# Condition-mixed channel transform and ternary gated feed-forward with residual

A Trainium2 kernel in raw Bass, and a series of changes to it. Each change is traced through the code, then its result is given.

The kernel first streams `w_gate`, `w_up` and `w_down` through raw slots: ScalarE and VectorE sum absolute values, and VectorE derives a threshold from the mean and writes negated ternary f8 tiles into the four buffers of `msk`. TensorE transposes those tiles as bf16 pairs into `ps[4]` and `ps[5]`, and ScalarE's `copy_T` evacuates them into `wgT`, `wuT`, `wrT` and `wdT`. Tokens go in chunks of 512: TensorE forms the mixed input and the gate, up and down products, while VectorE multiplies gate by up and adds the scaled down product to the residual in `xr`. From chunk 2 a seven-product scheme uses combined weights staged in `wcomb` and `dcomb`. Explicit semaphores order every engine and DMA, with counts derived from tables such as `loads`, `on_act` and `order0`.

## The inputs

The reference program's inputs, by name, type and shape:

~~~text
x: float32 [64, 64, 1024]
cond_128: float32 [64, 128]
L0_cond_W0: float32 [128, 128]
L0_cond_b0: float32 [128]
L0_cond_W1: float32 [128, 128]
L0_cond_b1: float32 [128]
L0_cond_W2: float32 [128, 8]
L0_cond_b2: float32 [8]
L0_cond_weight: float32 [8, 64, 64, 1]
L0_cond_bias_k: float32 [8, 64]
L0_ffn_w_gate: float32 [2752, 1024]
L0_ffn_w_up: float32 [2752, 1024]
L0_ffn_w_down: float32 [1024, 2752]
~~~

## The kernel

This version passes the check below. Parts that the changes do not touch are left out, as marked.

~~~python
import concourse.bass as bass
from concourse import mybir
from contextlib import ExitStack
def adaln_ternary_ffn(nc: bass.Bass, x, cond, w0, b0, w1, b1, w2, b2, wk, bias_k, w_gate, w_up, w_down, out):
    f32, bf16, f16, f8, i32 = (mybir.dt.float32, mybir.dt.bfloat16, mybir.dt.float16,
                               mybir.dt.float8e4, mybir.dt.int32)
    ALU, ACT, AX = mybir.AluOpType, mybir.ActivationFunctionType, mybir.AxisListType
    P = 128
    B, C, H = x.shape
    F = w_gate.shape[0]
    NK = wk.shape[0]
    EPS = 1e-5
    TOK = 512
    NT = TOK // P
    NC = B * C // TOK
    BC = TOK // C
    KH = H // P
    FT = F // P
    FR = F - FT * P
    assert FR == 64 and C == 64
    GU = 2 * FT + 1
    UP = FT + 1
    HB = H // TOK
    DN = NT * HB
    OO = P // NK
    OG = C // OO
    CT = 1024
    DP = -(-F // CT)
    L1_LOG = 13
    PROD = 2.0 ** -15
    EXPONENT = 0x7F800000
    NG, ND = FT + 1, KH * DP
    NQ = 2 * NG + ND
    tiles = []
    for w, order in ((w_gate, range(NG)), (w_up, [FT, *range(FT)])):
        for f in order:
            rows = min(P, F - f * P)
            tiles.append((w[f * P:f * P + rows, :], rows, H))
    for r in range(KH):
        for m in range(DP):
            cols = min(CT, F - m * CT)
            tiles.append((w_down[r * P:(r + 1) * P, m * CT:m * CT + cols], P, cols))
    SLOTS = ([("xr", t) for t in range(4)] + [("raw", 0)], [("wd", i) for i in range(5)],
# ... lines 44 to 49 left out
    loads += [(NG + m, True, True, s) for m, s in zip([*range(4, 19), *range(4)], held)]
    loads += [(NG + m, False, True, s) for m, s in zip((19, 20, 21), held)]
    HOLD = 9
    loads += [(2 * NG + n, True, False, (base[1:] + wd[:3])[i % 7]) for i, n in enumerate(range(HOLD, ND))]
    last = yy + [base[4], base[3], base[1], base[2], base[0]]
    loads += [(2 * NG + n, True, True, s) for n, s in enumerate(last)]
    loads += [(2 * NG + n, False, True, last[(n - HOLD) % HOLD]) for n in range(HOLD, ND)]
    def hidden(n):
        return n if n < NG else (n - 1) % NG
    summed = [e for e, (n, s, _, _) in enumerate(loads) if s]
    q_load = {n: e for e, (n, _, q, _) in enumerate(loads) if q}
    assert len(summed) == NQ and sorted(q_load) == list(range(NQ))
    SUM_DVE = (0, 1, 7, 10, 17, 20)
    on_act = [i not in SUM_DVE if i < NG else i % 4 != 1 if i < 2 * NG else
              i % 3 != 1 if i < 2 * NG + 12 else i % 2 == 0 for i in range(NQ)]
    def sum_count(i):
        return on_act[i], sum(on_act[k] == on_act[i] for k in range(i + 1))
    NM = 4
    SCD = 3
    HALF = TOK // 2
    KQ = KH // 2
    NPR = FT // 2
    NS = NPR + 1
    RING = 3
    BLK = KQ * P
    PART = 7 * BLK
    FIRST = 2
    A11, A21, A12, A22, S1, S2, S3, S4 = range(8)
    GRP = NPR // 2
    NCB = 2 * NPR + 1 + NPR
    OPERAND = {"P1": A11, "P6": S2, "P5": S1, "P2": A12, "P7": S3, "P4": A22, "P3": S4}
    SLOT = {"P1": 0, "P2": 1, "P4": 2, "P5": 3, "P6": 4, "P7": 5, "P3": 6}
    QUADS = ("P1", 0), ("P1", 1), ("P5", 0), ("P6", 0), ("P6", 1), ("P5", 1), ("P7", 0), ("P7", 1)
    DOWN = (QUADS + (("P4", 0), ("P4", 1), ("P3", 0), ("P2", 0), ("P2", 1), ("P3", 1)),
            QUADS + (("D", 0), ("D", 1), ("P4", 0), ("P4", 1), ("P3", 0), ("P2", 0), ("P2", 1), ("P3", 1)))
    ND2 = len(DOWN[0]) + len(DOWN[1])
    CHAIN = {"P1": "B", "P6": "B", "P7": "B", "P4": "B", "P2": "B", "P5": "C", "P3": "C", "D": "D"}
    AFTER = {"P6": "P1", "P7": "P6", "P4": "P7", "P2": "P4", "P3": "P5"}
    OUT = {"P1": (0, 0), "P2": (0, 0), "P6": (0, 1), "P3": (0, 1), "P4": (2, 0), "P7": (2, 1), "P5": (2, 1), "D": (2, 1)}
    BLOCK = {"P1": 0, "P6": 1, "P5": 2, "P2": 3, "P7": 4, "P4": 5, "P3": 6}
    order0 = [("T", 0), ("T", 1)]
    nt, ns = 2, NG
    def extend(what, first, count):
        order0.extend((what, first + i) for i in range(count))
        return first + count
# ... lines 95 to 118 left out
    with ctx:
        def sb(name, shape, dt):
            return ctx.enter_context(nc.sbuf_tensor(name, shape, dt))
        def sem(name):
            return ctx.enter_context(nc.semaphore(name))
# ... lines 124 to 144 left out
        scl = bbc
        raw5 = sb("raw5", [P, CT], f32)
        msk = sb("msk", [P, NM, CT], f8)
        junk = msk[:, :, :].rearrange("p m n -> p (m n)").bitcast(bf16)
        identb = sb("identb", [P, P], bf16)
        onesb = sb("onesb", [P, P], bf16)
        ones = sb("ones", [P, P], f32)
        attT = sb("attT", [NK, B], f32)
        biask = sb("biask", [NK, C], f32)
        wsum = sb("wsum", [P, ND], f32)
        tot = sb("tot", [P, 3], f32)
        mean = sb("mean", [P, 3], f32)
        thr = sb("thr", [P, 3], f32)
        nthr = sb("nthr", [P, 3], f32)
        kk = sb("kk", [P, 3], f32)
        p2t = sb("p2t", [P, NT], f32)
        osc = sb("osc", [P, NT], f32)
        def slot(which, i):
            if which == "xr":
                return xr[:, i, :]
            if which == "raw":
                return raw5[:, :]
            if which == "prod":
                return prod[:, :, :].rearrange("p a n -> p (a n)")
            if which == "inter":
                return inter[:, 2 * i:2 * i + 2, :].rearrange("p a n -> p (a n)")
# ... lines 171 to 174 left out
        def raw(e):
            n, _, _, s = loads[e]
            return slot(*s)[0:tiles[n][1], 0:tiles[n][2]]
        def part(f, i):
            return inter[:, f, :].bitcast(f16)[:, i * TOK:(i + 1) * TOK]
        def early(n):
            return inter[:, n, :]
# ... lines 182 to 196 left out
        attd = inter[:, 4:6, :].rearrange("p h (o b) -> p h o b", b=B // 2)
        def agg_copy(copy, h, g, done):
            half = B // 4
            src = ps[g][:, :].rearrange("p (o t e) -> p o t e", o=OO, e=2)
            dst = aT[:, :, :].rearrange("p t (o g) -> p o t g", g=OG)
            for e in range(2):
                copy(dst[e * C:(e + 1) * C, :, h * half:(h + 1) * half, g],
                     src[e * C:(e + 1) * C, :, :, e]).then_inc(done, 1)
        def bias_row(c):
            return biasd[bass.ds(c * BC, BC), :].rearrange("b o -> (b o)").unsqueeze(0).broadcast_to([P, TOK])
        def block_diagonal(eng, c, h):
            return eng.tensor_copy(ablk[h * C:(h + 1) * C, :, h * C:(h + 1) * C],
                                   aT[h * C:(h + 1) * C, bass.ds(c * NT, NT), :]).then_inc(s_ablk, 1)
        ps = [ctx.enter_context(nc.psum_tensor(f"ps{i}", [P, TOK], f32)) for i in range(8)]
        GUB, DNB, YB = ps[0:4], ps[4:6], ps[6:8]
        PB, PC, PA, WRB = (ps[0], ps[1]), (ps[2], ps[3]), ps[4], ps[5]
        DBANK = ({"B": (ps[5], ps[4]), "C": (ps[0], ps[2])},
                 {"B": (ps[1], ps[4]), "C": (ps[3], ps[5]), "D": (ps[0], ps[2])})
        wcomb = nc.dram_tensor("wcomb", [NS, 2, P, PART // 4], f32).ap()
        dcomb = nc.dram_tensor("dcomb", [NPR, P, PART // 4], f32).ap()
        biasd = nc.dram_tensor("biasd", [B, C], f32).ap()
# ... lines 218 to 222 left out
        def ring(p, h, b, k):
            at = ((p % RING) * 2 + h) * PART + b * BLK + k * P
            return wg_flat[:, at:at + P]
        def stage(i):
            return (raw5[:, :].bitcast(f8), msk_flat)[i % 2][:, 0:PART]
        yp_hl = (yp[:, :, :, :].rearrange("p k i n -> p (k i n)"),
                 wu_flat[:, 0:4 * KH * TOK].bitcast(f16))
        def operand(i, s):
            return yp_hl[i].rearrange("p (s k n) -> p s k n", s=8, k=KQ)[:, s, :, :]
        def both_halves(i, k):
            s = A11 if k < KQ else A12
            return yp_hl[i].rearrange("p (s k n) -> p s k n", s=8, k=KQ)[:, s:s + 2, k % KQ, :]
        def quarter(s):
            if s == S1:
                return prod[:, :, :].rearrange("p a n -> p (a n)").rearrange("p (k n) -> p k n", k=KQ)
            s = {S2: A11, S3: A21, S4: A12}.get(s, s)
            k, t = (s // 2) * KQ, (s % 2) * HALF
            return ys[:, k:k + KQ, t:t + HALF]
# ... lines 241 to 245 left out
        PAIRW = PART * 2 // 4
# ... lines 247 to 249 left out
        def a_block(p, s):
            at = {A21: 0, A11: 1, A12: 2, A22: 3}[s] * HALF
            return blocks4[p % 2][:, at:at + HALF]
        def s_block(s):
            return sums[:, (s - S1) * HALF:(s - S1 + 1) * HALF]
        def pair_parts(p, i, first, count):
            at = (p % GRP) * PAIRW
            return it_flat[:, at:at + PAIRW].bitcast(f16)[:, (i * 7 + first) * HALF:(i * 7 + first + count) * HALF]
        def wd_block(p, b):
            at = (p % GRP) * PART + b * BLK
            return wd_flat[:, at:at + BLK]
        psb = [p[:, :].bitcast(bf16) for p in ps]
        ps8 = [p[:, :].bitcast(f8) for p in ps]
        def quantised(n):
            rows, cols = tiles[n][1:]
            src, buf = raw(q_load[n]), msk[0:rows, n % NM, :]
            both = cols // (2 * P) * 2 * P
            parts = [(src[:, 0:both].rearrange("p (i c) -> p i c", i=2),
                      buf[:, 0:both].rearrange("p (c i) -> p i c", i=2))]
            if cols > both:
                parts.append((src[:, both:cols], buf[:, both:2 * cols - both].rearrange("p (c i) -> p i c", i=2)[:, 0, :]))
            return parts
# ... lines 272 to 277 left out
        s_cv = sem("s_cv")
        s_ca = sem("s_ca")
        s_agg = sem("s_agg")
        s_aggv = sem("s_aggv")
        s_agg1 = sem("s_agg1")
        slots = sorted({s for _, _, _, s in loads})
        s_raw = {s: sem(f"s_raw_{s[0]}{s[1]}") for s in slots}
        s_sum_act = sem("s_sum_act")
        s_sum_dve = sem("s_sum_dve")
        s_tot = sem("s_tot")
        s_totm = sem("s_totm")
        s_mean = sem("s_mean")
        s_thr = sem("s_thr")
        s_gtv = sem("s_gtv")
        s_q = sem("s_q")
        s_t = sem("s_t")
        s_te = sem("s_te")
        s_x = sem("s_x")
        s_xr = sem("s_xr")
        s_ablk = sem("s_ablk")
        s_bb = sem("s_bb")
        s_bbv = sem("s_bbv")
        s_bst = sem("s_bst")
        s_bias = sem("s_bias")
        s_y = sem("s_y")
        s_yv = sem("s_yv")
# ... lines 304 to 361 left out
        def _(sp):
# ... lines 363 to 366 left out
                3: (s_cond3, ((biask[:, :], bias_k),
                              (wk_sb[:, :, 0, :], wk.rearrange("k (a g) i z -> (k a) g (i z)", g=OG)),
                              (wk_sb[:, :, 1, :], wk.rearrange("k (a g) i z -> (k a) g (i z)", g=OG))))}
            def load_x(c):
                sp.dma_start(xa[:, :, :], xt[bass.ds(c * NT, NT), :, :].rearrange("t p h -> p t h")).then_inc(s_x, 16)
            def store(c):
                for d in range(DN):
                    t, n = d // HB, d % HB
                    sp.wait_ge(s_o, DN * c + d + 1)
                    sp.dma_start(ot[c * NT + t, :, n * TOK:(n + 1) * TOK],
                                 xr[:, t, n * TOK:(n + 1) * TOK]).then_inc(s_st[t], 16)
            def load_bias(c):
                sp.dma_start(bbc[:, :], bias_row(c)).then_inc(s_bias, 16)
            last_in = {}
            for e, (n, _, _, s) in enumerate(loads):
                if e in small:
                    for dst, src in small[e][1]:
                        sp.dma_start(dst, src).then_inc(small[e][0], 16)
                if e == 4:
                    load_x(0)
                if s in last_in:
                    n0, _, quant, _ = loads[last_in[s]]
                    if quant:
                        sp.wait_ge(s_q, n0 + 1)
                    else:
                        act, count = sum_count(summed.index(last_in[s]))
# ... lines 393 to 400 left out
            load_x(1)
            sp.wait_ge(s_q, NQ)
            load_bias(1)
            store(0)
            def next_x(c):
                sp.wait_ge(s_xr, NT * c + NT)
                sp.wait_ge(s_y, KH * c + KH)
                load_x(c + 1)
                sp.wait_ge(s_ysc, KH * c + SCD)
                load_bias(c + 1)
            def ring_load(p):
                at = (p % RING) * 2 * PART
                if p < NPR:
                    dst = wg_flat[:, at:at + 2 * PART].bitcast(f32).rearrange("p (h n) -> p h n", h=2)
                    sp.dma_start(dst, wcomb[p].rearrange("h p n -> p h n")).then_inc(s_ring[p % RING], 16)
                else:
                    sp.dma_start(wg_flat[:, at:at + PART].bitcast(f32), wcomb[p, 0]).then_inc(s_ring[p % RING], 16)
            def next_pairs(c):
                for p, before in ((0, NPR - 1), (1, NPR), (2, NPR - 2)):
                    sp.wait_ge(s_m3, NS * (c - FIRST) + before + 1)
                    ring_load(p)
            def down_load(g):
                dst = wd_flat[:, 0:GRP * PART].bitcast(f32).rearrange("p (q n) -> p q n", q=GRP)
                sp.dma_start(dst, dcomb[g * GRP:(g + 1) * GRP].rearrange("q p n -> p q n")).then_inc(s_wd, 16)
            def pairs(c):
                for p in range(RING, NS):
                    sp.wait_ge(s_m3, NS * (c - FIRST) + p - RING + 1)
# ... lines 428 to 448 left out
            def chunk(c):
                next_x(c)
                pairs(c)
                next_pairs(c)
                store2(c)
                sp.wait_ge(s_dn, DN * FIRST + ND2 * (c - FIRST) + ND2)
                down_load(0)
# ... lines 456 to 462 left out
        def raw_arrived(eng, e):
            s = loads[e][3]
            eng.wait_ge(s_raw[s], 16 * sum(x[3] == s for x in loads[:e + 1]))
        @block.gpsimd
        def _(pool):
# ... lines 468 to 472 left out
            nc.gpsimd.memset(ablk[:, :, :], 0.0)
            pool.wait_ge(s_ident0, 2)
            for m in (ident, identb[:, :]):
                nc.gpsimd.affine_select(out=m, in_=m, compare_op=ALU.not_equal, fill=1.0, base=0,
                                        pattern=[[-1, P]], channel_multiplier=1).then_inc(s_ident, 1)
            def next_chunk(c):
                for h in range(2):
                    if h:
                        pool.wait_ge(s_ablk, 2 * c + 1)
                        pool.sem_inc(s_turn_pool, 1)
                    block_diagonal(nc.gpsimd, c, h)
            pool.wait_ge(s_scl, 1)
            for k in range(SCD, KH):
                nc.gpsimd.tensor_tensor(ys[:, k, :], ys[:, k, :], scl[:, :], ALU.mult).then_inc(s_yscp, 1)
            def chunk(c):
                pool.wait_ge(s_y, KH * c + KH)
                next_chunk(c + 1)
            pool.wait_ge(s_agg1, 2 * OG)
            chunk(0)
            chunk(1)
            for i in range(NCB):
                pool.wait_ge(s_comb, i + 1)
                dst = wcomb[i // 2, i % 2] if i <= 2 * NPR else dcomb[i - 2 * NPR - 1]
                nc.gpsimd.dma_start(dst, stage(i).bitcast(f32)).then_inc(s_wst[i % 2], 16)
            with pool.Fori(2, NC - 1) as c:
                chunk(c)
        @block.tensor
        def _(pe):
            def mm(o, l, r, start=True, stop=True):
                return nc.tensor.matmul(o, l, r, start=start, stop=stop)
# ... lines 503 to 520 left out
            def agg_w(h, g):
                if h:
                    pe.wait_ge(s_aggv, 2 * (g + 1))
                mm(ps[g][:, :], wk_sb[:, g, :, :].rearrange("p d i -> p (d i)"),
                   attd[:, h, :, :].rearrange("p o b -> p (o b)")).then_inc(s_agg, 1)
            for g in range(OG):
                agg_w(0, g)
            def conv(c, k):
# ... lines 529 to 537 left out
                for t in range(NT):
                    last = mm(YB[k % 2][:, t * P:(t + 1) * P], xa[:, t, k * P:(k + 1) * P], ablk[:, t, :])
                last.then_inc(s_y, 1)
            def norms(c):
                pe.wait_ge(s_l1, KH * (c + 1))
                mm(YB[0][:, :], onesb[:, :], l1[:, :]).then_inc(s_norm, 1)
            def norms_T(c):
                pe.wait_ge(s_p2b, c + 1)
                for t in range(NT):
                    last = mm(YB[1][:, t:t + 1], p2b[0:1, t * P:(t + 1) * P], onesb[0:1, 0:1])
                last.then_inc(s_p2T, 1)
            def total(m):
                pe.wait_ge(s_tot, m + 1)
                pe.wait_ge(s_sum_act, sum(on_act[:(NG, 2 * NG, NQ)[m]]))
                if m == 0:
                    pe.wait_ge(s_pos, 1)
# ... lines 554 to 556 left out
            def transpose(n):
                rows, cols = tiles[n][1:]
                pe.wait_ge(s_q, n + 1)
                if n >= 2:
                    pe.wait_ge(s_te, n - 1)
                bank = psb[4 + n % 2]
                both = cols // (2 * P) * P
                width = both + cols % (2 * P)
                buf = msk[0:rows, n % NM, :].bitcast(bf16)
                for q in range(0, width, P):
                    w = min(P, width - q)
                    last = nc.tensor.transpose(bank[0:w, q:q + rows], buf[:, q:q + w], identb[0:rows, 0:rows])
                last.then_inc(s_t, 1)
            def waited(c):
                if not isinstance(c, int):
                    pe.sem_inc(s_turn_pe, 1)
            def group(c, j):
                if j < 4:
                    if isinstance(c, int) and c == 0:
                        pe.wait_ge(s_agg1, 2 * (j + 1))
                    else:
                        pe.wait_ge(s_uv, UP * c)
                elif j - 4 < FT:
                    pe.wait_ge(s_gv, FT * c + j - 3)
                else:
                    pe.wait_ge(s_uv, UP * c + j - 3 - FT)
                waited(c)
                for k in range(KH):
                    if j == 0:
                        pe.wait_ge(s_ylo, KH * c + k + 1)
                        waited(c)
                    if j < FT:
                        w = wgT[:, k, j * P:(j + 1) * P]
                    elif j == FT:
                        w = wrT[:, k, :]
                    else:
                        w = wuT[:, k, (j - UP) * P:(j - UP + 1) * P]
                    if isinstance(c, int) and c == 0 and j == 0 and k == KH // 2:
                        transpose(1)
                    for i in range(2):
                        last = mm(GUB[j % 4][:, :], w, yp[:, k, i, :], start=(k + i == 0), stop=(k == KH - 1 and i == 1))
                last.then_inc(s_gu, 1)
            def down(c, d):
                t, n = d // HB, d % HB
                if d >= 2:
                    pe.wait_ge(s_o, DN * c + d - 1)
                elif isinstance(c, int) and c == 0:
                    pe.wait_ge(s_te, NQ)
                else:
                    pe.wait_ge(s_o, DN * c)
# ... lines 607 to 611 left out
                for f in range(FT):
# ... lines 613 to 615 left out
                    for i in range(2):
                        last = mm(DNB[d % 2][:, :], part(f, i)[:, t * P:(t + 1) * P], wdT[:, f, cols],
                                  start=False, stop=(f == FT - 1 and i == 1))
                last.then_inc(s_dn, 1)
            def product(c, p, what):
                n = NS * (c - FIRST) + p
# ... lines 622 to 624 left out
                if what == "P1":
                    pe.wait_ge(s_ring[p % RING], 16 * ((4, 4, 3)[p % RING] * (c - FIRST) + p // RING + 1))
                    if p == 0:
                        if first:
                            pe.wait_ge(s_uv, UP * FIRST)
                        pe.wait_ge(s_o, done - ND2 + len(DOWN[0]) + DOWN[1].index(("D", 1)) + 1 if not first else DN * FIRST)
                    elif p == 1:
                        pe.wait_ge(s_o, done)
# ... lines 633 to 636 left out
                elif what == "P2":
                    if p == 0:
                        pe.wait_ge(s_o, done - (1 if not first else 0))
                    elif p == GRP + 1:
                        pe.wait_ge(s_o, done + DOWN[0].index(("P2", 1)) + 1)
# ... lines 642 to 677 left out
            def leftover(bank, t, n, start):
                cols, rows = slice(n * TOK, (n + 1) * TOK), slice(t * P, (t + 1) * P)
                for w, x in ((FT, inter_r[:, rows]), (FT - 1, f_last[0][:, rows]), (FT - 1, f_last[1][:, rows])):
                    last = nc.tensor.matmul(bank[:, :], x, wdT[:, w, cols], start=(start and w == FT), stop=True,
                                            skip_group_check=True)
                return last
# ... lines 684 to 757 left out
            def chunk(c, more):
                for j in range(GU):
                    group(c, j)
                    if more and j - UP - 11 in range(KH):
                        conv(c + 1, j - UP - 11)
                downs(c, more)
# ... lines 764 to 790 left out
        def _(act):
# ... lines 792 to 798 left out
            def hi_y(c, k):
                if isinstance(c, int) and c == 0 and k >= SCD:
                    act.wait_ge(s_yscp, k - SCD + 1)
                else:
                    act.wait_ge(s_ysc, KH * c + k + 1 - (0 if isinstance(c, int) and c == 0 else KH - SCD))
                nc.scalar.copy(yp[:, k, 0, :], ys[:, k, :]).then_inc(s_yhi, 1)
            def residual(c, t):
                act.wait_ge(s_x, 16 * (c + 1))
                if isinstance(c, int) and c == 0:
                    act.wait_ge(s_q, 1 + max(n for n, e in q_load.items() if loads[e][3] == ("xr", t)))
                else:
                    act.wait_ge(s_st[t], 16 * HB * c)
                nc.scalar.copy(xr[:, t, :], xa[:, t, :]).then_inc(s_xr, 1)
            def raw_sum(i):
                e = summed[i]
                n = loads[e][0]
                rows, col = tiles[n][1], hidden(n) if n < 2 * NG else n - 2 * NG
                if i == NG or i == 2 * NG:
                    act.wait_ge(s_tot, i // NG)
                raw_arrived(act, e)
                a, bufs = sum_count(i)[1], 2 if i < NG else 1
                if a > bufs:
                    act.wait_ge(s_sum_act, a - bufs)
                dst = junk[:, a % 2 * CT:(a % 2 + 1) * CT] if i < NG else g_r[:, :].bitcast(bf16)
                nc.scalar.activation(dst[0:rows, 0:tiles[n][2]], raw(e), ACT.Abs,
                                     accum_out=wsum[0:rows, col:col + 1]).then_inc(s_sum_act, 1)
            act.wait_ge(s_pe, 2)
            nc.scalar.activation(h1, ps[1][:, 0:B], ACT.Gelu, bias=b0_sb).then_inc(s_ca, 1)
# ... lines 827 to 831 left out
            act.wait_ge(s_bb, 1)
            nc.scalar.copy(biasb[:, :], ps[6][0:B, 0:C]).then_inc(s_bbv, 1)
            raw_sum(3)
            act.wait_ge(s_bbv, 1)
            nc.scalar.dma_start(biasd, biasb[:, :]).then_inc(s_bst, 16)
            act.wait_ge(s_bst, 16)
            nc.scalar.dma_start(bbc[:, :], bias_row(0)).then_inc(s_bias, 16)
            def copy_T(n):
                act.wait_ge(s_t, n + 1)
                bank = ps8[4 + n % 2]
                pairs = bank[:, 0:KH * P].rearrange("p (q f i) -> p i q f", f=P, i=2)
                def blocks(dst):
                    return dst.rearrange("p (i q) f -> p i q f", i=2)
                if n < 2 * NG:
                    f = hidden(n)
                    if f < FT:
                        dst = (wgT, wuT)[n // NG][:, :, f * P:(f + 1) * P]
                    else:
                        dst = wrT[:, :, (n // NG) * FR:(n // NG + 1) * FR]
                    rows = tiles[n][1]
                    nc.scalar.copy(blocks(dst), pairs[:, :, :, 0:rows], saturate=False).then_inc(s_te, 1)
                    return
                r, m = divmod(n - 2 * NG, DP)
                f0, nf = m * (CT // P), min(CT // P, FT - m * (CT // P))
                last = nc.scalar.copy(blocks(wdT[:, f0:f0 + nf // 2 * 2, r * P:(r + 1) * P]),
                                      pairs[:, :, 0:nf // 2, :], saturate=False)
                if f0 + nf == FT:
                    nc.scalar.copy(wdT[:, FT - 1, r * P:(r + 1) * P], pairs[:, 0, nf // 2, :], saturate=False)
                    for h in range(2):
                        last = nc.scalar.copy(wdT[h * FR:(h + 1) * FR, FT, r * P:(r + 1) * P],
                                              pairs[0:FR, 0, nf // 2 + 1, :], saturate=False)
                last.then_inc(s_te, 1)
            for n in (4, 5, 6, 8, 9):
                raw_sum(n)
            for k, n in enumerate((11, 12, 13, 14, 15, 16, 18, 19)):
                magnitudes(0, k)
                raw_sum(n)
            raw_sum(21)
            for g in range(OG):
                act.wait_ge(s_agg, OG + g + 1)
                agg_copy(nc.scalar.copy, 1, g, s_agg1)
            for k in range(KH):
                hi_y(0, k)
            copy_T(0)
            def gate(c, f):
# ... lines 877 to 879 left out
                if isinstance(c, int) and c == 0:
                    for n, e in q_load.items():
                        if loads[e][3] == ("inter", f // 2):
                            act.wait_ge(s_q, n + 1)
                nc.scalar.copy(inter[:, f, :], GUB[f % 4][:, :]).then_inc(s_gv, 1)
            def up(c, u):
                if u == 0:
                    act.wait_ge(s_gu, GU * c + FT + 1)
                    if isinstance(c, int) and c == 0:
                        before = [n for what, n in order0[:order0.index(("U", 0))] if what == "S"]
                        act.wait_ge(s_sum_act, sum(on_act[:max(before) + 1]))
                    nc.scalar.copy(g_r[C:P, :], GUB[FT % 4][0:C, :]).then_inc(s_gr, 1)
                    act.wait_ge(s_uv, UP * c + 1)
                    nc.scalar.copy(hi_r[C:P, :], prod[C:P, 0, :]).then_inc(s_hir, 1)
                    nc.scalar.copy(inter_r[0:C, :], prod[C:P, 0, :]).then_inc(s_uhi, 1)
                else:
                    act.wait_ge(s_uv, UP * c + u + 1)
                    nc.scalar.copy(part(u - 1, 0), prod[:, u % 2, :]).then_inc(s_uhi, 1)
            for what, n in order0:
                if what == "T" and n:
# ... lines 900 to 912 left out
            def chunk(c, more):
                for f in range(FT):
                    gate(c, f)
                    if f - 4 in range(NT):
                        residual(c, f - 4)
                for u in range(UP):
                    up(c, u)
                    if more and u - 12 in range(KH):
                        magnitudes(c + 1, u - 12)
                hi_quarters(c + 1)
            def hi_quarters(c):
                act.wait_ge(s_ysc, KH * c + SCD)
                for s in range(8):
                    if s >= S1:
                        act.wait_ge(s_sy, 4 * (c - FIRST) + {S1: 1, S2: 3, S3: 3, S4: 4}[s])
                    nc.scalar.copy(operand(0, s), quarter(s)).then_inc(s_yhi, 1)
            chunk(1, True)
            def width(p):
                return TOK if p < NPR else HALF
            def copy_p1(c, p):
                n, w = NS * (c - FIRST) + p, width(p)
                act.wait_ge(s_m1, n + 1)
                if p or not (isinstance(c, int) and c == FIRST):
                    act.wait_ge(s_c11, n)
                nc.scalar.copy(t1[:, 0:w], PB[p % 2][:, 0:w]).then_inc(s_t1, 1)
            def copy_p16(c, p):
                n, w = NS * (c - FIRST) + p, width(p)
                act.wait_ge(s_m6, n + 1)
                if p >= 2:
                    act.wait_ge(s_c12, n - 1)
                nc.scalar.copy(q6[p % 2][:, 0:w], PB[p % 2][:, 0:w]).then_inc(s_q6, 1)
            def copy_p167(c, p):
                n, w = NS * (c - FIRST) + p, width(p)
                act.wait_ge(s_m7, n + 1)
                if p:
                    act.wait_ge(s_c22, n)
                nc.scalar.copy(q67[:, 0:w], PB[p % 2][:, 0:w]).then_inc(s_q67, 1)
# ... lines 950 to 956 left out
            def hi_blocks(c, p):
                act.wait_ge(s_i12, NPR * (c - FIRST) + p + 1)
                nc.scalar.copy(pair_parts(p, 0, 0, 3), blocks4[p % 2][:, HALF:4 * HALF]).then_inc(s_hiA, 1)
            def hi_sums(c, p):
                act.wait_ge(s_sums, 4 * (NPR * (c - FIRST) + p) + 4)
                nc.scalar.copy(pair_parts(p, 0, 3, 4), sums).then_inc(s_hiS, 1)
# ... lines 963 to 994 left out
        def _(dve):
            V = nc.vector
            def raw_sum(i):
                e = summed[i]
                n = loads[e][0]
                rows, col = tiles[n][1], hidden(n) if n < 2 * NG else n - 2 * NG
                raw_arrived(dve, e)
                V.tensor_reduce(wsum[0:rows, col:col + 1], raw(e), AX.X, ALU.add,
                                apply_absolute_value=True).then_inc(s_sum_dve, 1)
# ... lines 1004 to 1012 left out
            V.tensor_scalar(att, ex, rsum, None, ALU.mult).then_inc(s_cv, 1)
            V.tensor_reduce(mask, ident.rearrange("p (k o) -> p o k", o=OO), AX.X, ALU.add).then_inc(s_cv, 1)
            dve.wait_ge(s_cv, 5)
            V.tensor_copy(attr.rearrange("b (k o) -> b k o", o=OO),
                          att.unsqueeze(2).broadcast_to([B, NK, OO])).then_inc(s_cv, 1)
            dve.wait_ge(s_pe, 5)
            V.tensor_copy(attT[:, :], ps[4][0:NK, 0:B]).then_inc(s_cv, 1)
# ... lines 1020 to 1022 left out
            for h in range(2):
                V.tensor_tensor(attd[:, h, :, :],
                                attrT[:, h * B // 2:(h + 1) * B // 2].unsqueeze(1).broadcast_to([P, OO, B // 2]),
                                mask.unsqueeze(2).broadcast_to([P, OO, B // 2]), ALU.mult).then_inc(s_cv, 1)
            for g in range(OG):
                dve.wait_ge(s_agg, g + 1)
                agg_copy(V.tensor_copy, 0, g, s_aggv)
                if g < 2:
                    raw_sum(g)
            dve.wait_ge(s_aggv, 2 * OG)
            for h in range(2):
                block_diagonal(V, 0, h)
            def conv(c, k):
                dve.wait_ge(s_y, KH * c + k + 1)
                if k == 0:
                    dve.wait_ge(s_bias, 16 * (c + 1))
                    if not (isinstance(c, int) and c == 0):
                        dve.wait_ge(s_yhi, KH * c)
                        dve.wait_ge(s_ylo, KH * c)
                V.tensor_tensor(ys[:, k, :], YB[k % 2][:, :], bbc[:, :], ALU.add).then_inc(s_yv, 1)
                if k >= 1:
                    add_l1(c, k - 1)
                if k == KH - 1:
                    add_l1(c, k)
            def add_l1(c, k):
# ... lines 1048 to 1052 left out
                else:
                    dve.wait_ge(s_l1, KH * c + k)
                    V.tensor_tensor(l1[:, :], l1[:, :], ab[:, k % 2, :], ALU.add).then_inc(s_l1, 1)
            def scales(c):
                dve.wait_ge(s_norm, c + 1)
                V.tensor_scalar(p2[:, :], YB[0][:, :], 2.0 ** -60, None, ALU.max).then_inc(s_pos, 1)
                dve.wait_ge(s_pos, c + 1)
                V.tensor_scalar(p2[:, :].bitcast(i32), p2[:, :].bitcast(i32), EXPONENT, None,
                                ALU.bitwise_and).then_inc(s_p2, 1)
                dve.wait_ge(s_p2, c + 1)
                V.tensor_scalar(scl[:, :].bitcast(i32), p2[:, :].bitcast(i32), -1.0,
                                float((2 * 127 + L1_LOG) << 23), ALU.mult, ALU.add).then_inc(s_scl, 1)
                V.tensor_copy(p2b[:, :], p2[0:1, :]).then_inc(s_p2b, 1)
                dve.wait_ge(s_scl, c + 1)
            def scale_y(c, k):
                V.tensor_tensor(ys[:, k, :], ys[:, k, :], scl[:, :], ALU.mult).then_inc(s_ysc, 1)
            def split_y(c, k):
                dve.wait_ge(s_yhi, KH * c + k + 1)
                V.tensor_tensor(yp[:, k, 1, :], ys[:, k, :], yp[:, k, 0, :], ALU.subtract).then_inc(s_ylo, 1)
            def out_scales(c):
                dve.wait_ge(s_p2T, c + 1)
                V.tensor_copy(p2t[:, :], YB[1][:, 0:NT]).then_inc(s_p2v, 1)
            def out_scales2(c):
                dve.wait_ge(s_p2v, c + 1)
                dve.wait_ge(s_kk, 3)
                V.scalar_tensor_tensor(osc[:, :], p2t[:, :], kk[:, 2:3], p2t[:, :],
                                       ALU.mult, ALU.mult).then_inc(s_osc, 1)
            def partition_sums(m, n):
                i = (NG, 2 * NG, NQ)[m]
                dve.wait_ge(s_sum_act, sum(on_act[:i]))
                dve.wait_ge(s_sum_dve, i - sum(on_act[:i]))
                V.tensor_reduce(tot[:, m:m + 1], wsum[:, 0:n], AX.X, ALU.add).then_inc(s_tot, 1)
            def threshold(m):
                dve.wait_ge(s_totm, m + 1)
                V.tensor_scalar(mean[:, m:m + 1], YB[0][:, 0:1], 1.0 / (F * H), None, ALU.mult).then_inc(s_mean, 1)
                dve.wait_ge(s_mean, m + 1)
                V.tensor_scalar(nthr[:, m:m + 1], mean[:, m:m + 1], EPS, -0.5, ALU.add, ALU.mult)
                V.tensor_scalar(thr[:, m:m + 1], mean[:, m:m + 1], EPS, 0.5, ALU.add, ALU.mult).then_inc(s_thr, 1)
                dve.wait_ge(s_thr, m + 1)
            def quantise(n):
                m, e = min(n // NG, 2), q_load[n]
                rows = tiles[n][1]
                raw_arrived(dve, e)
                if n >= NM:
                    dve.wait_ge(s_t, n - NM + 1)
                for src, dst in quantised(n):
                    last = V.tensor_scalar(dst, src, thr[0:rows, m:m + 1], None, ALU.is_gt, saturate=False)
                last.then_inc(s_gtv, 1)
                dve.wait_ge(s_gtv, n + 1)
                for src, dst in quantised(n):
                    last = V.scalar_tensor_tensor(dst, src, nthr[0:rows, m:m + 1], dst, ALU.is_lt, ALU.subtract,
                                                  saturate=False)
                last.then_inc(s_q, 1)
            def weight_scales():
                V.tensor_scalar(kk[:, 0:1], mean[:, 0:1], -(2.0 ** -(2 * L1_LOG)) / PROD, None, ALU.mult).then_inc(s_kk, 1)
                dve.wait_ge(s_kk, 1)
                V.tensor_tensor(kk[:, 1:2], kk[:, 0:1], mean[:, 1:2], ALU.mult).then_inc(s_kk, 1)
                dve.wait_ge(s_kk, 2)
                V.tensor_tensor(kk[:, 2:3], kk[:, 1:2], mean[:, 2:3], ALU.mult).then_inc(s_kk, 1)
            def product(c, u):
                dve.wait_ge(s_gu, GU * c + FT + u + 1)
                if u >= 2:
                    dve.wait_ge(s_uhi, UP * c + u - 1)
                    dve.wait_ge(s_ulo, UP * c + u - 1)
                elif not (isinstance(c, int) and c == 0):
                    dve.wait_ge(s_uhi, UP * c)
                    dve.wait_ge(s_ulo, UP * c)
                bank = GUB[(FT + u) % 4]
                if u == 0:
                    dve.wait_ge(s_gr, c + 1)
                    V.scalar_tensor_tensor(prod[C:P, 0, :], bank[C:P, :], PROD, g_r[C:P, :],
                                           ALU.mult, ALU.mult).then_inc(s_uv, 1)
                else:
                    dve.wait_ge(s_gv, FT * c + u)
                    V.scalar_tensor_tensor(prod[:, u % 2, :], bank[:, :], PROD, inter[:, u - 1, :],
                                           ALU.mult, ALU.mult).then_inc(s_uv, 1)
            def split(c, u):
                if u == 0:
                    dve.wait_ge(s_hir, c + 1)
                    dve.wait_ge(s_uhi, UP * c + 1)
                    if not (isinstance(c, int) and c == 0):
                        dve.wait_ge(s_dn, DN * c)
                    V.tensor_tensor(inter_r[C:P, :], prod[C:P, 0, :], hi_r[C:P, :], ALU.subtract).then_inc(s_ulo, 1)
                else:
                    dve.wait_ge(s_uhi, UP * c + u + 1)
                    V.tensor_tensor(part(u - 1, 1), prod[:, u % 2, :], part(u - 1, 0),
                                    ALU.subtract).then_inc(s_ulo, 1)
            def output(c, d):
                t, n = d // HB, d % HB
# ... lines 1142 to 1145 left out
                V.scalar_tensor_tensor(xr[:, t, cols], DNB[d % 2][:, :], osc[:, t:t + 1], xr[:, t, cols],
                                       ALU.mult, ALU.add).then_inc(s_o, 1)
            for k in range(KH):
                conv(0, k)
# ... lines 1150 to 1212 left out
            def lo_quarter(c, s):
                dve.wait_ge(s_yhi, KH * c + s + 1)
                V.tensor_tensor(operand(1, s), quarter(s), operand(0, s), ALU.subtract).then_inc(s_ylo, 1)
# ... lines 1216 to 1269 left out
            def chunk(c, more):
                for i in range(DN - 1, NCB - 3):
                    combine(i)
                for u in range(UP):
                    if u in (1, 4, 7):
                        combine(NCB - 3 + u // 3)
                    product(c, u)
                    if u >= 1:
                        split(c, u - 1)
                    if more and u - 12 in range(KH):
                        conv(c + 1, u - 12)
                split(c, UP - 1)
                outputs(c, more)
            chunk(1, True)
            g, u = slice(0, HALF), slice(HALF, TOK)
            def width(p):
                return TOK if p < NPR else HALF
            def later(c):
                return not (isinstance(c, int) and c == FIRST)
# ... lines 1289 to 1319 left out
            def i22(c, p):
                dve.wait_ge(s_c22, NS * (c - FIRST) + p + 1)
                V.scalar_tensor_tensor(a_block(p, A22), rr[:, u], PROD, rr[:, g], ALU.mult, ALU.mult).then_inc(s_i22, 1)
# ... lines 1323 to 1331 left out
            def i12(c, p):
                dve.wait_ge(s_c12, NS * (c - FIRST) + p + 1)
                V.scalar_tensor_tensor(a_block(p, A12), rr[:, u], PROD, rr[:, g], ALU.mult, ALU.mult).then_inc(s_i12, 1)
            def i21(c, p):
                dve.wait_ge(s_m4, NS * (c - FIRST) + p + 1)
                dve.wait_ge(s_g21, NPR * (c - FIRST) + p + 1)
                V.scalar_tensor_tensor(a_block(p, A21), PB[p % 2][:, u], PROD, g21, ALU.mult, ALU.mult).then_inc(s_i21, 1)
# ... lines 1339 to 1347 left out
            def sum4(c, p):
                m = NPR * (c - FIRST) + p
                dve.wait_ge(s_i12, m + 1)
                dve.wait_ge(s_sums, 4 * m + 3)
                V.tensor_tensor(s_block(S4), a_block(p, A12), s_block(S2), ALU.subtract).then_inc(s_sums, 1)
            def lo_a(c, p):
                dve.wait_ge(s_hiA, NPR * (c - FIRST) + p + 1)
                V.tensor_tensor(pair_parts(p, 1, 0, 3), blocks4[p % 2][:, HALF:4 * HALF], pair_parts(p, 0, 0, 3),
                                ALU.subtract).then_inc(s_loA, 1)
            def lo_s(c, p):
                dve.wait_ge(s_hiS, NPR * (c - FIRST) + p + 1)
                V.tensor_tensor(pair_parts(p, 1, 3, 4), sums, pair_parts(p, 0, 3, 4), ALU.subtract).then_inc(s_loS, 1)
# ... lines 1360 to 1448 left out
_INS = ['x', 'cond_128', 'L0_cond_W0', 'L0_cond_b0', 'L0_cond_W1', 'L0_cond_b1', 'L0_cond_W2', 'L0_cond_b2',
        'L0_cond_weight', 'L0_cond_bias_k', 'L0_ffn_w_gate', 'L0_ffn_w_up', 'L0_ffn_w_down']
_OUTS = [((64, 64, 1024), 'float32')]
def kernel(**inputs):
# ... lines 1453 to 1458 left out
    for name in _INS:
        a = _np.ascontiguousarray(inputs[name])
        arrays[f"in_{name}_dram"] = a
        args.append(nc.dram_tensor(f"in_{name}_dram", a.shape, _mybir.dt.from_np(a.dtype), kind="ExternalInput").ap())
    for i, (shape, dtype) in enumerate(_OUTS):
        dt = _mybir.dt.from_np(_np.dtype(dtype))
        args.append(nc.dram_tensor(f"out_{i}_dram", shape, dt, kind="ExternalOutput").ap())
# ... lines 1466 to 1469 left out
~~~

## The check

Each version is built for the chip and then run in the instruction-level simulator with its race detector on. The run must end, and the outputs must be finite and agree with the reference within bounds. A version can fail by a data race (a PSUM bank conflict among them), a semaphore race, a deadlock, NaN or inf, wrong values, a read of memory that it has not written, or a refusal by the build. The simulator fills memory that was never written with NaN and refuses most reads of bytes that still belong to an earlier tile.

## Change 1, to the kernel above

~~~diff
--- before.py
+++ after.py
@@ -853,13 +853,14 @@
                     return
                 r, m = divmod(n - 2 * NG, DP)
                 f0, nf = m * (CT // P), min(CT // P, FT - m * (CT // P))
-                last = nc.scalar.copy(blocks(wdT[:, f0:f0 + nf // 2 * 2, r * P:(r + 1) * P]),
-                                      pairs[:, :, 0:nf // 2, :], saturate=False)
+                last = nc.scalar.activation(blocks(wdT[:, f0:f0 + nf // 2 * 2, r * P:(r + 1) * P]),
+                                            pairs[:, :, 0:nf // 2, :], ACT.Sign, saturate=False)
                 if f0 + nf == FT:
-                    nc.scalar.copy(wdT[:, FT - 1, r * P:(r + 1) * P], pairs[:, 0, nf // 2, :], saturate=False)
+                    nc.scalar.activation(wdT[:, FT - 1, r * P:(r + 1) * P], pairs[:, 0, nf // 2, :], ACT.Sign,
+                                         saturate=False)
                     for h in range(2):
-                        last = nc.scalar.copy(wdT[h * FR:(h + 1) * FR, FT, r * P:(r + 1) * P],
-                                              pairs[0:FR, 0, nf // 2 + 1, :], saturate=False)
+                        last = nc.scalar.activation(wdT[h * FR:(h + 1) * FR, FT, r * P:(r + 1) * P],
+                                                    pairs[0:FR, 0, nf // 2 + 1, :], ACT.Sign, saturate=False)
                 last.then_inc(s_te, 1)
             for n in (4, 5, 6, 8, 9):
                 raw_sum(n)
~~~

In copy_T, the three ScalarE copies that evacuate transposed w_down tiles from ps8 into wdT become activations with ACT.Sign. Two things are to be checked: whether every w_down value that quantise leaves in msk and the transpose brings to ps8 is one that Sign maps to the number a copy would give, and whether the s_te increment still follows the tile's last write to wdT.

`quantise` writes each tile in two passes. The first leaves `src > thr`, 0 or 1; the second leaves `(src < nthr) - dst`. `thr` is half of a mean of absolute values plus `EPS`, and `nthr` is its negative, so both comparisons never hold together and the bytes are -1, 0 or +1. The `w_up` loads name `m` up to 21, so `NG` is 22 and F is 2752. The last column tile has 704 columns; its 192 past `both` = 512 fill only even bytes, and `copy_T` reads those with index 0 of `pairs`. Sign maps -1, 0 and +1 to themselves, so `wdT` holds what a copy would leave.

`last` is the single activation of a full tile, or, where `f0 + nf == FT`, the fourth of four. The Trainium skill's page "PSUM — Partial Sum Buffer" states that ScalarE's queue is strict FIFO and that an attached increment fires on completion. Each tile adds one, so `pe.wait_ge(s_te, n - 1)` covers the bank's reader and `pe.wait_ge(s_te, NQ)` covers all 68 tiles before `down` reads `wdT`.

Verdict: it passes the check.

Result: the version passed the check.

## Change 2, on top of change 1

This one passes the check and is taken as given; a later change starts from it.

~~~diff
--- before.py
+++ after.py
@@ -28,6 +28,7 @@
     DP = -(-F // CT)
     L1_LOG = 13
     PROD = 2.0 ** -15
+    QUANTUM = 2.0 ** -9
     EXPONENT = 0x7F800000
     NG, ND = FT + 1, KH * DP
     NQ = 2 * NG + ND
@@ -154,8 +155,8 @@
         wsum = sb("wsum", [P, ND], f32)
         tot = sb("tot", [P, 3], f32)
         mean = sb("mean", [P, 3], f32)
-        thr = sb("thr", [P, 3], f32)
-        nthr = sb("nthr", [P, 3], f32)
+        unit = sb("unit", [P, 3], f32)
+        per_unit = sb("per_unit", [P, 3], f32)
         kk = sb("kk", [P, 3], f32)
         p2t = sb("p2t", [P, NT], f32)
         osc = sb("osc", [P, NT], f32)
@@ -287,8 +288,8 @@
         s_tot = sem("s_tot")
         s_totm = sem("s_totm")
         s_mean = sem("s_mean")
-        s_thr = sem("s_thr")
-        s_gtv = sem("s_gtv")
+        s_unit = sem("s_unit")
+        s_per = sem("s_per")
         s_q = sem("s_q")
         s_t = sem("s_t")
         s_te = sem("s_te")
@@ -849,7 +850,7 @@
                     else:
                         dst = wrT[:, :, (n // NG) * FR:(n // NG + 1) * FR]
                     rows = tiles[n][1]
-                    nc.scalar.copy(blocks(dst), pairs[:, :, :, 0:rows], saturate=False).then_inc(s_te, 1)
+                    nc.scalar.activation(blocks(dst), pairs[:, :, :, 0:rows], ACT.Sign, saturate=False).then_inc(s_te, 1)
                     return
                 r, m = divmod(n - 2 * NG, DP)
                 f0, nf = m * (CT // P), min(CT // P, FT - m * (CT // P))
@@ -1087,9 +1088,10 @@
                 dve.wait_ge(s_totm, m + 1)
                 V.tensor_scalar(mean[:, m:m + 1], YB[0][:, 0:1], 1.0 / (F * H), None, ALU.mult).then_inc(s_mean, 1)
                 dve.wait_ge(s_mean, m + 1)
-                V.tensor_scalar(nthr[:, m:m + 1], mean[:, m:m + 1], EPS, -0.5, ALU.add, ALU.mult)
-                V.tensor_scalar(thr[:, m:m + 1], mean[:, m:m + 1], EPS, 0.5, ALU.add, ALU.mult).then_inc(s_thr, 1)
-                dve.wait_ge(s_thr, m + 1)
+                V.tensor_scalar(unit[:, m:m + 1], mean[:, m:m + 1], EPS, -1.0 / QUANTUM, ALU.add, ALU.mult).then_inc(s_unit, 1)
+                dve.wait_ge(s_unit, m + 1)
+                V.reciprocal(per_unit[:, m:m + 1], unit[:, m:m + 1]).then_inc(s_per, 1)
+                dve.wait_ge(s_per, m + 1)
             def quantise(n):
                 m, e = min(n // NG, 2), q_load[n]
                 rows = tiles[n][1]
@@ -1097,12 +1099,7 @@
                 if n >= NM:
                     dve.wait_ge(s_t, n - NM + 1)
                 for src, dst in quantised(n):
-                    last = V.tensor_scalar(dst, src, thr[0:rows, m:m + 1], None, ALU.is_gt, saturate=False)
-                last.then_inc(s_gtv, 1)
-                dve.wait_ge(s_gtv, n + 1)
-                for src, dst in quantised(n):
-                    last = V.scalar_tensor_tensor(dst, src, nthr[0:rows, m:m + 1], dst, ALU.is_lt, ALU.subtract,
-                                                  saturate=False)
+                    last = V.tensor_scalar(dst, src, per_unit[0:rows, m:m + 1], None, ALU.mult, saturate=False)
                 last.then_inc(s_q, 1)
             def weight_scales():
                 V.tensor_scalar(kk[:, 0:1], mean[:, 0:1], -(2.0 ** -(2 * L1_LOG)) / PROD, None, ALU.mult).then_inc(s_kk, 1)
@@ -1120,6 +1117,8 @@
                     dve.wait_ge(s_ulo, UP * c)
                 bank = GUB[(FT + u) % 4]
                 if u == 0:
+                    if isinstance(c, int) and c == 0:
+                        dve.wait_ge(s_q, 1 + max(n for n, e in q_load.items() if loads[e][3] == ("prod", 0)))
                     dve.wait_ge(s_gr, c + 1)
                     V.scalar_tensor_tensor(prod[C:P, 0, :], bank[C:P, :], PROD, g_r[C:P, :],
                                            ALU.mult, ALU.mult).then_inc(s_uv, 1)
~~~

## Change 3, on top of change 2

~~~diff
--- before.py
+++ after.py
@@ -850,7 +850,7 @@
                     else:
                         dst = wrT[:, :, (n // NG) * FR:(n // NG + 1) * FR]
                     rows = tiles[n][1]
-                    nc.scalar.activation(blocks(dst), pairs[:, :, :, 0:rows], ACT.Sign, saturate=False).then_inc(s_te, 1)
+                    nc.scalar.copy(blocks(dst), pairs[:, :, :, 0:rows], saturate=False).then_inc(s_te, 1)
                     return
                 r, m = divmod(n - 2 * NG, DP)
                 f0, nf = m * (CT // P), min(CT // P, FT - m * (CT // P))
~~~

For the gate and up weights, copy_T returns from ACT.Sign to a plain copy, while quantise keeps its single multiply by per_unit. Two things are to be checked: whether the values copied into wgT, wuT and wrT are the ternary weights that the reference multiplies by, and whether the factors in kk match the size of one step in those buffers.

`quantise` makes one multiply by `per_unit`, the reciprocal of `(mean + EPS) * (-1.0 / QUANTUM)`. A weight w is therefore stored as -w / (mean + EPS) times 2^-9. The smallest step of float8e4 is 2^-9, so near zero `msk` holds a negated whole number of such steps: a weight of two means becomes two steps, not one. In the version it starts from, Sign turned each of these into -1, 0 or +1. A copy keeps both the 2^-9 size and the counts above one, so `wgT`, `wuT` and `wrT` do not hold ternary weights.

`weight_scales` multiplies `mean[:, 0:1]`, `mean[:, 1:2]`, `mean[:, 2:3]` and `-(2.0 ** -(2 * L1_LOG)) / PROD`. No power of `QUANTUM` stands in it, so it assumes unit steps in all three matrices. `wdT` still has them through Sign. The gate and up banks each carry 2^-9, so their product in `prod` carries 2^-18, and so do the `DNB` sums. `output` adds that remnant, scaled by `osc`, to `xr`. The feed-forward term nearly vanishes and the output is little more than the residual; the missing clip at one step is a second, smaller error.

Verdict: it gives wrong values.

Result: the version gave wrong values.

~~~text
output 0 (64, 64, 1024): relative error 9.993e-01 (under 2e-2 is asked for); farthest at (10, 4, 689): 1.6273305416107178 for -178.2498016357422
~~~

## Change 4, to the kernel above

~~~diff
--- before.py
+++ after.py
@@ -59,7 +59,7 @@
     summed = [e for e, (n, s, _, _) in enumerate(loads) if s]
     q_load = {n: e for e, (n, _, q, _) in enumerate(loads) if q}
     assert len(summed) == NQ and sorted(q_load) == list(range(NQ))
-    SUM_DVE = (0, 1, 7, 10, 17, 20)
+    SUM_DVE = (0, 1, 7, 10, 17, 21)
     on_act = [i not in SUM_DVE if i < NG else i % 4 != 1 if i < 2 * NG else
               i % 3 != 1 if i < 2 * NG + 12 else i % 2 == 0 for i in range(NQ)]
     def sum_count(i):
~~~

SUM_DVE names sum 21 in place of sum 20, which changes on_act and the counts from sum_count. Two things are to be checked: whether each engine's stream runs exactly the sums that on_act assigns to it, raw_sum(20) and raw_sum(21) included, and whether each wait on s_sum_act or s_sum_dve covers the sum that last used the junk half or raw slot being reused.

ScalarE's printed stream names its sums outright: 3, then 4, 5, 6, 8, 9, then 11 to 16, 18, 19, then `raw_sum(21)`. The new `SUM_DVE` makes `on_act[20]` true and `on_act[21]` false, yet no `raw_sum(20)` stands between 19 and 21, and ScalarE still runs sum 21. The totals over `NG` = 22 stay 16 and 6, but the stream no longer matches the table.

For the raw slot, `raw_arrived` waits on the slot's own DMA semaphore, so the input of sum 21 is there. For `junk`, `sum_count(21)` now gives the place among VectorE's sums 0, 1, 7, 10, 17, 21, so `a` is 6. `raw_sum(21)` waits only for `s_sum_act` at 4 and writes half 0. That half was last written by `raw_sum(18)`, whose `a` is 19 - 5 = 14; `raw_sum(19)`, with `a` = 15, waited for 13. No wait reaches 14, so two activations write the same part of `msk` unordered: a data race. What the sums leave in that half is scratch that no printed line reads, so a chip's results would not depend on which write lands last.

Verdict: it fails with a data race.

Result: the version failed with a data race.

~~~text
RaceCondition: Single-core race (core 0)
WRITE(msk) without proper synchronization with prior op WRITE(msk) which is Activation instruction #27, but this WRITE is only synchronized with Activation instructions through #25.
Prior Instruction I-8884 : ACT Activation wait:S[s_sum_act]>=12 out=[dt.bfloat16@msk_set:[[2048, 128], [1, 1024]], dt.float32@wsum_set+18:[[24, 128], [1, 1]]] in=[dt.float32@wuT_set+1024:[[5376, 128], [1, 1024]], 0, 1, 0] func=ActivationFunctionType.Abs  update:S[s_sum_act]++1
Current Instruction I-8893 : ACT Activation wait:S[s_sum_act]>=4 out=[dt.bfloat16@msk_set:[[2048, 64], [1, 1024]], dt.float32@wsum_set+21:[[24, 64], [1, 1]]] in=[dt.float32@wuT_set+4096:[[5376, 64], [1, 1024]], 0, 1, 0] func=ActivationFunctionType.Abs  update:S[s_sum_act]++1
~~~
